# A change to a kernel

A Trainium2 kernel in Tile. Each change is traced through the code before it is run; then its result is given, and at the end why.

## The inputs

The reference program's inputs, by name, type and shape:

~~~text
x: float32 [4, 8, 512, 512]
L0_conv_Wq: float32 [512, 512]
L0_conv_bnq_g: float32 [512]
L0_conv_bnq_b: float32 [512]
L0_conv_bnq_m: float32 [512]
L0_conv_bnq_v: float32 [512]
L0_conv_Wk: float32 [512, 512]
L0_conv_bnk_g: float32 [512]
L0_conv_bnk_b: float32 [512]
L0_conv_bnk_m: float32 [512]
L0_conv_bnk_v: float32 [512]
L0_conv_Wv: float32 [512, 512]
L0_conv_bnv_g: float32 [512]
L0_conv_bnv_b: float32 [512]
L0_conv_bnv_m: float32 [512]
L0_conv_bnv_v: float32 [512]
L0_conv_Wp: float32 [512, 512]
L0_conv_bnp_g: float32 [512]
L0_conv_bnp_b: float32 [512]
L0_conv_bnp_m: float32 [512]
L0_conv_bnp_v: float32 [512]
L0_conv_bias_table: float32 [1023, 8]
L0_conv_gate_scale: float32 [512]
L0_conv_gate_shift: float32 [512]
L1_conv_w: float32 [8, 1, 13, 13]
L2_conv_weight: float32 [8, 8, 3, 3]
L2_conv_bias: float32 [8]
L3_conv_weight: float32 [8, 8, 3, 3]
L3_conv_bias: float32 [8]
~~~

## The kernel

This version passes the check below. Parts that the changes do not touch are left out, as marked.

~~~python
import math
from contextlib import ExitStack
import numpy as np
import concourse.bass as bass
import concourse.tile as tile
from concourse import bass_isa, mybir
from concourse._compat import with_exitstack
from concourse.masks import make_identity
F32 = mybir.dt.float32
BF16 = mybir.dt.bfloat16
F16 = mybir.dt.float16
F32R = mybir.dt.float32r
F8 = mybir.dt.float8e4
AF = mybir.ActivationFunctionType
ALU = mybir.AluOpType
AX = mybir.AxisListType
PSUM = bass.MemoryType.PSUM
P = 128
T, B, N, D, H = 4, 8, 512, 512, 8
DH = D // H
NC = N // P
SQ = 32
G = 4
PAIR = B // G
EPS = 1e-5
MAX_Q = 127.0
ROUND = 12582912.0
K1, R1 = 13, 6
PH, NV = 4, D // 4
W1_IN, W1_OUT = 28, 16
W1_N = N // W1_OUT
X1_R, X1_U = N + 2 * R1, (D + 2 * R1) // PH
SHIFTS = 4
# ... lines 34 to 36 left out
OCT, QUAD = 8, 4
HALF, QP = P // 2, P // 4
W2_N = N // W2_ROWS
N_PREP = W2_N // 2 + 1
N_3 = W2_N // 2 + 1
LAG = 2
RING = W2_N + 2 * LAG + 5
BN = [f"L0_conv_bn{n}_{s}" for n in "qkvp" for s in "gbmv"]
COLS = BN + ["L0_conv_gate_scale", "L0_conv_gate_shift"]
def shape_constants():
# ... lines 47 to 49 left out
    ind = (group[:, None] == np.arange(G)).astype(np.float32)
    same = (group[:, None] == group[None, :]).astype(np.float32)
    slide = np.zeros((K1, PH, W1_IN + W1_OUT - 1, PH), np.float32)
    for d in range(K1):
        slide[d, np.arange(PH), W1_OUT - 1 + d, np.arange(PH)] = 1
    eye = np.zeros((P // PH, PH, SHIFTS, W1_OUT, PH), np.float32)
    for o in range(W1_OUT):
        for f in range(PH):
            eye[o + R1, (f + R1) % PH, (f + R1) // PH, o, f] = 1
    inside = (p // B != OCT - 1).astype(np.float32)[:, None]
    c128 = np.concatenate([block, same, ind, inside, eye.reshape(P, -1)], 1)
    def rows(n, first_out, slots):
        into = np.zeros((3, B, 2, n, n, B), np.float32)
        for o in range(n):
            for k in range(2):
                for i, row in enumerate(slots):
                    dy = row + k * n - (o + first_out) + 1
                    if 0 <= dy < 3:
                        into[dy, np.arange(B), k, o, i, np.arange(B)] = 1
        return into.reshape(3 * B, -1)
    c24 = np.concatenate([rows(OCT, 0, [*range(OCT - 1), -1]), rows(QUAD, 1, range(QUAD))], 1)
    return c128, slide.reshape(K1, -1), c24
@with_exitstack
def network(ctx: ExitStack, tc: tile.TileContext, i: dict, out: bass.AP):
    nc = tc.nc
    x_in = i["x"]
    x1d = [[tc.dram_tile([X1_R, PH * X1_U], F32, name=f"x1_{t}_{b}") for b in range(B)] for t in range(T)]
    x2d = [tc.dram_tile([N * B, D], F32, name=f"x2_{t}") for t in range(T)]
    const = ctx.enter_context(tc.tile_pool(name="const", bufs=1))
    small = ctx.enter_context(tc.tile_pool(name="small", bufs=2))
    block = const.tile([P, P], F32, name="block")
    nc.gpsimd.dma_start(block, i["c128"][:, :P])
    ident = const.tile([P, P], F32, name="ident")
    make_identity(nc, ident)
    n_half = PAIR * N * 2
    avg = const.tile([P, P], F32, name="avg")
    nc.vector.memset(avg, 1.0 / n_half)
    avg_quarter = const.tile([P, P], F32, name="avg_quarter")
    nc.vector.memset(avg_quarter, 0.5 / n_half)
    neg_half = const.tile([P, 4 * G], F32, name="neg_half")
    nc.vector.memset(neg_half, -0.5)
    def group_steps(stats, n_groups, n, mask, weights, psum, name, n_each=D // 2, bufs=2, then=None):
        mean, m2 = stats[:, :, :, 1], stats[:, :, :, 2]
        gs = [P, n_groups]
        buf = small.tile([P, n_groups, n], F32, tag="gbuf", name=f"gbuf_{name}")
        part_sum = small.tile(gs, F32, tag="gsum", name=f"gsum_{name}")
        m = small.tile(gs, F32, tag=f"gmean_{bufs}", name=f"gmean_{name}", bufs=bufs)
        r = small.tile(gs, F32, tag=f"grstd_{bufs}", name=f"grstd_{name}", bufs=bufs)
        masks = mask.unsqueeze(1).to_broadcast([P, n_groups, n]) if mask is not None else None
        def over_partitions(src):
            nc.vector.tensor_reduce(part_sum, src, AX.X, ALU.add)
            yield
            ps = psum.tile(gs, F32, tag="misc", name=f"gps_{name}")
            nc.tensor.matmul(ps, lhsT=weights, rhs=part_sum, start=True, stop=True)
            yield
            return ps
        if mask is None:
            nc.vector.tensor_copy(m, (yield from over_partitions(mean)))
        else:
            nc.vector.tensor_mul(buf, mean, masks)
            nc.vector.tensor_copy(m, (yield from over_partitions(buf)))
        if then is not None:
            then(m)
        nc.vector.tensor_sub(buf, mean, m.unsqueeze(2).to_broadcast([P, n_groups, n]))
        nc.vector.tensor_mul(buf, buf, buf)
        nc.vector.scalar_tensor_tensor(
            buf, m2, 1.0 / n_each, buf, op0=ALU.mult, op1=ALU.add
        )
        if mask is not None:
            nc.vector.tensor_mul(buf, buf, masks)
        nc.vector.tensor_scalar_add(r, (yield from over_partitions(buf)), EPS)
        nc.gpsimd.tensor_tensor(r, r, neg_half[:, :n_groups], op=ALU.pow)
        return m, r
    def group_stats(*args, **kwargs):
        steps = group_steps(*args, **kwargs)
        while True:
            try:
                next(steps)
            except StopIteration as end:
                return end.value
    r1 = const.tile([P, G, T], F32, name="r1")
    mr1 = const.tile([P, G, T], F32, name="mr1")
    band1d = tc.dram_tile([K1_P, W1_OUT * B * SHIFTS * PH], F32, name="band1d")
    w_sum = const.tile([P, B], F32, name="w_sum")
    def norm1(g, psum):
        m, r = group_stats(
            st1[g].rearrange("p t b c k (h z) -> p t (b c k h) z", z=3), T, PAIR * NC * 4, None,
            avg_quarter, psum, f"x1_{g}", n_each=D // 4,
        )
        nc.vector.tensor_copy(r1[:, g, :], r)
        nc.vector.tensor_mul(mr1[:, g, :], m, r)
    first = ctx.enter_context(ExitStack())
    shared = first.enter_context(tc.tile_pool(name="shared", bufs=1))
    st1 = [shared.tile([P, T, PAIR, NC, 2, 6], F32, name=f"st1_{g}") for g in range(2)] * 2
    with ExitStack() as s:
        head = layer0(
            s, tc, i, x_in, x1d, ident, block, avg, group_stats, st1, norm1, band1d, r1, w_sum, shared
        )
    def pool(name, bufs=1, **where):
        return tc.tile_pool(name=name, bufs=bufs, reuse_waits="tile", **where)
    late = ctx.enter_context(pool("late", side="right"))
    c_late = late.tile([P, P + G + 1], F32, name="c_late")
    nc.gpsimd.dma_start(c_late, i["c128"][:, P : 2 * P + G + 1])
    avg_same, ind, inside = c_late[:, :P], c_late[:, P : P + G], c_late[:, P + G :]
    nc.vector.tensor_scalar_mul(avg_same, avg_same, 1.0 / n_half)
    m2 = late.tile([P, T, G], F32, name="m2")
    r2 = late.tile([P, T, G], F32, name="r2")
    most = late.tile([P, G], F32, name="most")
    early = {
        "x": ctx.enter_context(pool("x2", 7, side="right")),
        "y": ctx.enter_context(pool("y2", 2, side="right")),
        "o": ctx.enter_context(pool("o3", 6, side="right")),
    }
    with ExitStack() as s:
        ps_1 = s.enter_context(pool("ps_2", space=PSUM))
        st2 = s.enter_context(pool("st2")).tile(
            [P, T, B, W1_N // 2 // N_PS1, 6], F32, name="st2"
        )
        layer1 = Layer1(
            s, tc, x1d, x2d, avg, group_steps, r1, mr1, st2, m2, r2, most, w_sum, head, ps_1, pool
        )
        layer1.group(0)
# ... lines 172 to 187 left out
):
    nc = tc.nc
    half_scale = 0.5 / math.sqrt(D)
    ps_mm = s.enter_context(tc.tile_pool(name="ps_mm", bufs=7, space=PSUM))
    ps_1 = s.enter_context(tc.tile_pool(name="ps_1", bufs=1, space=PSUM))
    wpool = s.enter_context(tc.tile_pool(name="w0", bufs=1))
    n_x1 = W1_N * X1_U
    wv = shared.tile([P, NC * D], F32, tag="v", name="w_v")
    wkq = shared.tile([P, max(2 * NC * D, n_x1)], F32, tag="kq", name="w_kq")
# ... lines 197 to 200 left out
    eye = shared.tile([K1_P, SHIFTS, M1], F32, name="eye")
    c_twice = {n: wpool.tile([P, D], F32, name=f"c2_{n}") for n in "vkp"}
    toep = [wpool.tile([P, H, 3, N // 2 + P], BF16, name=f"toep_{j}") for j in range(3)]
    wpT = [wpool.tile([P, NC, D], F32R, name=f"wp_{j}") for j in range(2)]
    cols = wpool.tile([P, len(COLS), NC], F32, name="cols")
    a_half = wpool.tile([P, 4, NC], F32, name="a_half")
    c_half = wpool.tile([P, 4, NC], F32, name="c_half")
    xp = s.enter_context(tc.tile_pool(name="x0", bufs=4))
    xqp = s.enter_context(tc.tile_pool(name="xq0", bufs=1))
    small0 = s.enter_context(tc.tile_pool(name="s0", bufs=4))
    x1p = s.enter_context(tc.tile_pool(name="x1p", bufs=2))
    state = s.enter_context(tc.tile_pool(name="state", bufs=1))
    work = s.enter_context(tc.tile_pool(name="work", bufs=1))
    def load_weights(n, engine):
        rows = i[f"wT_{n}"].rearrange("(q c a) e -> q a c e", c=NC, a=SQ)
        for q in range(P // SQ):
            engine.dma_start(wT[n][q * SQ : (q + 1) * SQ], rows[q])
    nc.scalar.dma_start(cols.rearrange("p a b -> p (a b)"), i["cols"])
    bn = cols[:, :16, :].rearrange("p (n s) c -> p n s c", s=4)
    def batch_norms():
        neg_half = wpool.tile([P, 4, NC], F32, name="nh0")
# ... lines 222 to 234 left out
    def as_rows_of(cols, rows):
        n = cols.shape[1]
        ps = ps_mm.tile([n, P], F32, tag="mm", name="ps_rows")
        nc.tensor.transpose(ps, cols, ident)
        nc.scalar.copy(rows[:n], ps)
        return rows[:n]
    def rows_of():
        return work.tile([P, 2, P], F32, tag="kvb", name="rows", bufs=2)
    def along_free(rows, j):
        n = rows.shape[0]
        ps = ps_mm.tile([P, D], F32, tag="mm", name="ps_free")
        for c in range(NC):
            at = NC * j + c
            nc.tensor.matmul(
                ps[:, c * P : (c + 1) * P], lhsT=ident[:n, at : at + 1].to_broadcast([n, P]),
                rhs=rows, start=True, stop=True,
            )
        return ps
    def phases(x):
        return x.rearrange("p (v g) -> p g v", g=PH)
    def prepare_in(n):
        j = "qkvp".index(n)
        scale = along_free(a_rows, j)
        for k in range(NC):
            nc.vector.tensor_mul(wT[n][:, k, :], wT[n][:, k, :], scale)
        return nc.scalar.mul(c_twice[n], along_free(c_rows, j), 2.0).ins
    n_h, n_u = N - 1, toep[0].shape[3]
    def split_bias():
        parts = tc.dram_tile([3, H * 3 * n_h], BF16, name="bias_parts")
        src = state.tile([3 * H, 2, n_h], F32, tag="h_o", name="bias_table")
        own, same = src[:, 0, :], src[:, 1, :]
        nc.vector.memset(same, 0.0)
        def rows(first):
            return bass.AP(i["table"].tensor, first * N // 2, [[2 * N - 1, H], [1, n_h]])
        for x, first in enumerate((1, 2, 0)):
            cut = slice(x * H, (x + 1) * H)
            nc.scalar.dma_start(own[cut], rows(first))
            if x > 0:
                nc.scalar.dma_start(same[cut], rows(1))
        nc.vector.tensor_sub(own, own, same)
        nc.vector.tensor_scalar_mul(own, own, math.sqrt(D))
        part = state.tile([3 * H, 3, n_h], BF16, tag="h_p", name="bias_part")
        for z in range(3):
            nc.vector.tensor_copy(part[:, z, :], own)
            if z < 2:
                nc.vector.tensor_sub(own, own, part[:, z, :])
        for x in range(3):
            nc.scalar.dma_start(
                bass.AP(
                    parts.tensor, parts.offset + x * n_h,
                    [[3 * n_h, H], [H * 3 * n_h, 3], [1, n_h]],
                ),
                part[x * H : (x + 1) * H],
            )
        return parts
    def prepare_bias(parts):
        for h in range(0, H, 2):
            for z in range(3):
                hankel = state.tile(
                    [P, 6, n_u], BF16, tag="h_o" if (h + z) % 2 else "h_p", name="hankel"
                )
                nc.scalar.dma_start(
                    hankel,
                    bass.AP(
                        parts.tensor, parts.offset + (z * H + h) * 3 * n_h,
                        [[1, P], [n_h, 6], [1, n_u]],
                    ),
                )
                nc.scalar.copy(
                    toep[z][:, h : h + 2].rearrange("p h x u -> p (h x) u"), hankel[:, :, ::-1]
                )
    def prepare_out():
        gate_scale, gate_shift = cols[:, 16, :], cols[:, 17, :]
        scale_wp = work.tile([P, 2, D], F32, tag="so8", name="scale_wp")
        scale, wp = scale_wp[:, 0, :], scale_wp[:, 1, :]
        nc.scalar.copy(scale, along_free(a_rows, 3))
        shift = ps_1.tile([P, NC], F32, tag="misc", name="shift")
        for k in range(NC):
            wp32 = work.tile([P, D], F32, tag="so", name="wp32", bufs=2)
            nc.scalar.dma_start(wp32, i["wT_p"][k * P : (k + 1) * P, :])
            for e in range(NC):
                nc.tensor.matmul(
                    shift[:, e : e + 1],
                    lhsT=wp32[:, e * P : (e + 1) * P],
                    rhs=gate_shift[:, k : k + 1],
                    start=k == 0 and e == 0,
                    stop=k == NC - 1,
                    skip_group_check=True,
                )
            nc.vector.scalar_tensor_tensor(
                wp.rearrange("p (g v) -> p g v", g=PH), phases(wp32),
                gate_scale[:, k : k + 1], phases(scale), op0=ALU.mult, op1=ALU.mult,
            )
            nc.scalar.copy(wpT[0][:, k, :], wp)
            nc.vector.tensor_sub(wp, wp, wpT[0][:, k, :].bitcast(F32))
            nc.scalar.copy(wpT[1][:, k, :], wp)
        c = c_half[:, 3, :]
        nc.vector.tensor_sub(c, shift, bn[:, 3, 2, :])
        nc.vector.tensor_mul(c, c, a_half[:, 3, :])
        nc.vector.scalar_tensor_tensor(c, bn[:, 3, 1, :], 0.5, c, op0=ALU.mult, op1=ALU.add)
        rows = rows_of()[:, 0]
        nc.scalar.mul(
            c_twice["p"].rearrange("p (g v) -> p g v", g=PH),
            phases(along_free(as_rows_of(c, rows), 0)), 2.0,
        )
    def load_x(b, t, name):
        got = []
        for c in range(NC):
            xt = xp.tile([P, D], F32, tag="x", name=f"{name}_{b}_{t}_{c}")
            nc.sync.dma_start(xt, x_in[t, b, c * P : (c + 1) * P, :])
            got.append(xt)
        return got
    def load_quarters(b, t):
        xt = xqp.tile([P, N // SQ, P], F32, tag="xq", name=f"xq_{b}_{t}")
        rows = x_in[t, b].rearrange("(j s) (q f) -> q s j f", s=SQ, f=P)
        for q in range(P // SQ):
            nc.sync.dma_start(xt[q * SQ : (q + 1) * SQ], rows[q])
        return xt
    def as_rows(xt):
        flat = xt.rearrange("p j f -> p (j f)")
        return [flat[:, c * D : (c + 1) * D] for c in range(NC)]
    def count(xt, stats, pair):
        for c in range(NC):
            nc.vector.bn_stats(stats[:, pair, c, :], xt[c])
    def norm_of(g, t, stats):
        return group_stats(
            stats.rearrange("p b c (h z) -> p (b c h) z", z=3).unsqueeze(1), 1, PAIR * NC * 2,
            None, avg, ps_1, f"x0_{g}_{t}", bufs=2 * T + 1,
        )
    def new_stats(g, t):
        return small0.tile([P, PAIR, NC, 6], F32, tag="st0", name=f"st0_{g}_{t}")
    def neuron_o(ps, j, t, spikes):
        scale, most = half_scale * 2**t, float(2**t)
        h = h_of["o"][:, j, :]
        v = work.tile([P, N], F32, tag="v", name="v_o", bufs=2)
        if t == 0:
            nc.scalar.mul(v, ps, scale)
        else:
            nc.vector.scalar_tensor_tensor(v, ps, scale, h, op0=ALU.mult, op1=ALU.add)
        nc.vector.tensor_scalar(spikes, v, most, None, op0=ALU.is_ge, saturate=False)
        if t < T - 1:
            nc.vector.scalar_tensor_tensor(h, v, most, v, op0=ALU.is_lt, op1=ALU.mult)
    def neuron_q(ps, c, t, spikes):
        a_col, c_col = a_half[:, 0, c : c + 1], c_half[:, 0, c : c + 1]
        h = h_of["q"][:, c, :]
        v = work.tile([P, N], F32, tag="v", name="v_q", bufs=2)
        if t == 0:
            nc.vector.tensor_scalar(v, ps, a_col, c_col, op0=ALU.mult, op1=ALU.add)
        else:
            nc.vector.scalar_tensor_tensor(v, ps, a_col, h, op0=ALU.mult, op1=ALU.add)
        nc.vector.tensor_scalar(spikes, v, 1.0, None, op0=ALU.is_ge, saturate=False)
        if t < T - 1:
            nc.vector.scalar_tensor_tensor(v, v, 1.0, v, op0=ALU.is_lt, op1=ALU.mult)
            nc.scalar.activation(h, v, AF.Identity, bias=c_col, scale=0.5)
    def potential(ps, n, c, t):
        before = c_twice[n] if t == 0 else h_of[n][:, c, :]
        v = work.tile([P, D], F32, tag="v", name=f"v_{n}", bufs=2)
        op = nc.vector.scalar_tensor_tensor(v, before, 0.5, ps, op0=ALU.mult, op1=ALU.add)
        potentials.append(op.ins)
        return v
    def keep(v, n, c, t):
        if t < T - 1:
            h = h_of[n][:, c, :]
            nc.vector.scalar_tensor_tensor(h, v, 1.0, v, op0=ALU.is_lt, op1=ALU.mult)
            nc.gpsimd.tensor_add(h, h, c_twice[n])
    def transposed(xt, k):
        xk = work.tile([P, N], F32, tag="xn", name="xn", bufs=5)
        nc.vector.transpose(
            xk.rearrange("p (j s) -> p j s", s=SQ), xt[:, :, k * SQ : (k + 1) * SQ]
        )
        return xk
    def new_spikes():
        return {
            "q": work.tile([P, NC, 2, N], F8, tag="q", name="q"),
            "v": work.tile([P, NC, H, 2, DH], F8, tag="vtok", name="vtok"),
            "both": work.tile([P, 2, H, 2, DH], F8, tag="both", name="both"),
            "kvb": [],
        }
    def project_in(n, c, xn, got, t):
        ps = ps_mm.tile([P, D], F32, tag="mm", name="ps_in")
        cut = slice(c * P, (c + 1) * P)
        for k in range(NC):
            lhsT, rhs = (wT["q"][:, k, cut], xn[k]) if n == "q" else (xn[k][:, cut], wT[n][:, k, :])
            mm = nc.tensor.matmul(ps, lhsT=lhsT, rhs=rhs, start=k == 0, stop=k == NC - 1)
        if n == "q":
            neuron_q(ps, c, t, got["q"][:, c, t % 2, :])
        else:
            v = potential(ps, n, c, t)
            out, own = got["k"][:, c, :], v
            if n == "v":
                out, own = got["v"][:, c, :, t % 2, :], v.rearrange("p (h e) -> p h e", e=DH)
            nc.vector.tensor_scalar(out, own, 1.0, None, op0=ALU.is_ge, saturate=False)
            keep(v, n, c, t)
        return mm.ins
    def keys_values(got, t):
        k, v, two = got["k"], got["v"], t % 2
        nc.vector.tensor_tensor(
            got["both"][:, :, :, two, :], v[:, :2, :, two, :], v[:, 2:, :, two, :], op=ALU.add,
            saturate=False,
        )
        kv = ps_mm.tile([P, NC, P], F32, tag="mm", name="ps_kv")
        for j in range(NC):
            for c in range(NC):
                nc.tensor.matmul(
                    kv[:, j, :], lhsT=k[:, c, j * P : (j + 1) * P],
                    rhs=v[:, c, 2 * j : 2 * j + 2, two, :],
                    start=j == 0 and c == 0, stop=c == NC - 1, skip_group_check=True,
                )
        kvb = work.tile([P, NC, P], F16, tag="kvb", name="kvb", bufs=2)
        nc.vector.tensor_mul(kvb, kv, block.unsqueeze(1).to_broadcast([P, NC, P]))
        got["kvb"].append(kvb)
    def attend(got, t):
        q, v, both = got["q"], *(
            got[n].rearrange("p c h t e -> p c h (t e)") for n in ("v", "both")
        )
        spikes = work.tile([P, NC, 2, N], F8, tag="so8", name="so8")
        half = N // 2
        common, own = {}, {}
        def biased(out, src, h, x, start):
            for c in range(2):
                u = P * (1 - c)
                for z in range(3):
                    nc.tensor.matmul(
                        out, lhsT=src[:, c, h, :], rhs=toep[z][:, h, x, u : u + half],
                        start=start and c == 0 and z == 0, stop=c == 1 and z == 2,
                        skip_group_check=True,
                    )
        def shared_part(j):
            common[j] = ps_mm.tile([P, 2, half], F32, tag="mm", name="ps_x")
            for two in range(2):
                biased(common[j][:, two, :], both, 2 * j + two, 0, two == 0)
        def own_part(h):
            own[h] = ps = ps_mm.tile([P, 2, half], F32, tag="mm", name="ps_own")
            nc.scalar.copy(
                ps, common[h // 2][:, h % 2, :].unsqueeze(1).to_broadcast([P, 2, half])
            )
            biased(ps[:, 0, :], v[:, 2:], h, 1, False)
            biased(ps[:, 1, :], v[:, :2], h, 2, False)
        def finish(j):
            ps = [ps_mm.tile([P, N], F32, tag="mm", name=f"ps_f{a}") for a in range(2)]
            for two in range(2):
                rows = own[2 * j + two].rearrange("p a n -> p (a n)")
                for a in range(2):
                    nc.scalar.copy(
                        ps[a][two * DH : (two + 1) * DH, :], rows[a * DH : (a + 1) * DH, :]
                    )
            for a in range(2):
                nc.tensor.matmul(
                    ps[a], lhsT=got["kvb"][a][:, j, :], rhs=q[:, j, a, :], start=False, stop=True,
                    skip_group_check=True,
                )
                neuron_o(ps[a], j, t + a, spikes[:, j, a, :])
        shared_part(0)
        own_part(0)
        for j in range(NC):
            if j + 1 < NC:
                shared_part(j + 1)
            own_part(2 * j + 1)
            if j + 1 < NC:
                own_part(2 * j + 2)
            finish(j)
        return spikes
    def project_out(so, c, xt, b, t):
        dst = x1d[t][b]
        last = D + 2 * R1 - 1
        ps = ps_mm.tile([P, D], F32, tag="mm", name="ps_out")
        tokens = work.tile([P, NC, P], F32R, tag="so", name="so", bufs=2)
        nc.scalar.copy(tokens, so[:, :, t % 2, c * P : (c + 1) * P])
        for k in range(NC):
            for z in range(2):
                nc.tensor.matmul(
                    ps, lhsT=tokens[:, k, :], rhs=wpT[z][:, k, :],
                    start=k == 0 and z == 0, stop=k == NC - 1 and z == 1,
                )
        v = potential(ps, "p", c, t)
        x1 = x1p.tile([P, PH, X1_U], F32, tag="x1", name=f"x1s_{b}_{t}_{c}")
        by_phase = xt.rearrange("p (v g) -> p g v", g=PH)
        for z in range(2):
            f, u = (2 * z + R1) % PH, (2 * z + R1) // PH
            own = x1[:, f : f + 2, u : u + NV]
            two = slice(2 * z, 2 * z + 2)
            nc.vector.scalar_tensor_tensor(
                own, v.rearrange("p (g v) -> p g v", g=PH)[:, two, :], 1.0,
                by_phase[:, two, :], op0=ALU.is_ge, op1=ALU.add,
            )
            nc.vector.bn_stats(st1[b // PAIR][:, t, b % PAIR, c, z, :], own)
        keep(v, "p", c, t)
        for f in range(PH):
            right = D + R1 + (f - R1 - D) % PH
            for first, end, mirror in ((f, R1, 2 * R1), (right, last + 1, 2 * (last - R1))):
                n = len(range(first, end, PH))
                u, fm, um = first // PH, (mirror - first) % PH, (mirror - first) // PH
                nc.gpsimd.tensor_copy(
                    x1[:, f, u : u + n], x1[:, fm, um - n + 1 : um + 1][:, ::-1]
                )
        flat = x1.rearrange("p f u -> p (f u)")
        at = R1 + c * P
        nc.gpsimd.dma_start(dst[at : at + P, :], flat)
        for n in range(R1):
            if c == 0:
                nc.scalar.dma_start(dst[n : n + 1, :], flat[R1 - n : R1 - n + 1, :])
            if c == NC - 1:
                row = P - 1 - R1 + n
                nc.scalar.dma_start(dst[X1_R - 1 - n : X1_R - n, :], flat[row : row + 1, :])
    steps = [(b, t) for b in range(B) for t in range(T)]
    last = len(steps) - 1
    norms, xs, xns = {}, {}, {}
    potentials = []
    def statistics(g, t, pair, xt):
        key = g, t
        if pair == 0:
            norms[key] = new_stats(g, t)
        count(xt, norms[key], pair)
        if pair == PAIR - 1:
            norms[key] = norm_of(g, t, norms[key])
    def transpose(n, k):
        if n <= last:
            b, t = steps[n]
            if k == 0:
                m, r = norms[b // PAIR, t]
                flat = xs[n].rearrange("p j f -> p (j f)")
                nc.vector.tensor_scalar(flat, flat, m, r, op0=ALU.subtract, op1=ALU.mult)
            xns.setdefault(n, []).append(transposed(xs[n], k))
            if k == NC - 1:
                del xs[n]
    def load(n):
        if n <= last:
            xs[n] = load_quarters(*steps[n])
    def next_group(n):
        g, j = divmod(n + 1, PAIR * T)
        if g + 1 < G:
            t, pair = divmod(j, PAIR)
            statistics(g + 1, t, pair, load_x((g + 1) * PAIR + pair, t, "xs"))
    def start_layer1():
        band = shared.tile([K1_P, W1_OUT, B, SHIFTS, PH], F32, tag="v", name="band1")
        nc.sync.dma_start(band.rearrange("p r c s o -> p (r c s o)"), band1d)
        x = shared.tile([K1_P, W1_N, X1_U], F32, tag="kq", name="x1_0_0")
        load_image(nc, x, x1d[0][0])
        bt = shared.tile([K1_P, SHIFTS, M1], F32, name="bt_0_0")
        image_bands(nc, bt, band, 0, r1[:, 0, 0:1], eye)
        return band, eye, x, bt
    normed = batch_norms()
    rows = rows_of()
    a_rows = as_rows_of(a_half.rearrange("p n c -> p (n c)"), rows[:, 0])
    c_rows = as_rows_of(c_half[:, :3, :].rearrange("p n c -> p (n c)"), rows[:, 1])
    with tc.issue_after(normed):
        load(0)
        statistics(0, 0, 0, as_rows(xs[0]))
        statistics(0, 0, 1, load_x(1, 0, "xs"))
        for n in "vkq":
            load_weights(n, nc.sync)
        bias_parts = split_bias()
    for k in range(NC):
        transpose(0, k)
    prepare_in("v")
    first = []
    h_of = {n: state.tile([P, NC, N], F32, tag=f"h_{n}", name=f"h_{n}") for n in "vkq"}
    for n in range(last + 3):
        done = n - 2
        if done >= 0:
            b, t = steps[done]
            if done % 2 == 0:
                with tc.issue_after(did) if done == 0 else ExitStack():
                    so = attend(spikes, t)
            residual = load_x(b, t, "xr")
            if done == last - 1:
                head = start_layer1()
        if n <= last:
            if n % 2 == 0:
                spikes = new_spikes()
            spikes["k"] = work.tile([P, NC, D], F8, tag="k", name="k")
            g, j = divmod(n, PAIR * T)
            if n > 0:
                load(n + 1)
            if j == 2 and g > 0:
                norm1(g - 1, ps_1)
            if g == 0 and 0 < n < T - 1:
                statistics(0, n + 1, 0, as_rows(xs[n + 1]))
                statistics(0, n + 1, 1, load_x(1, n + 1, "xs"))
            if n > 0:
                next_group(n - 1)
        for a, name in enumerate("vkq"):
            for c in range(NC):
                if n <= last:
                    did = project_in(name, c, xns[n], spikes, steps[n][1])
                if (n, name, c) == (0, "v", 0):
                    first += [prepare_in("k"), did, potentials[0]]
                    with ExitStack() as behind:
                        for op in first:
                            behind.enter_context(tc.issue_after(op))
                        load(1)
                        statistics(0, 1, 0, as_rows(xs[1]))
                        statistics(0, 1, 1, load_x(1, 1, "xs"))
                if done >= 0 and a < 2 and c % 2:
                    project_out(so, 2 * a + c // 2, residual[2 * a + c // 2], b, t)
                if a == 2 and c % 2:
                    transpose(n + 1, c // 2)
            if name == "k" and n <= last:
                keys_values(spikes, steps[n][1])
        if n <= last:
            del xns[n]
        for k in range(2, NC):
            transpose(n + 1, k)
        if n == 0:
            with ExitStack() as behind:
                for op in first:
                    behind.enter_context(tc.issue_after(op))
                prepare_bias(bias_parts)
                prepare_out()
                next_group(-1)
                bands1(tc, i, band1d, w_sum, eye, ps_mm, state)
            for name in "op":
                h_of[name] = state.tile([P, NC, N], F32, tag=f"h_{name}", name=f"h_{name}")
    return head
def bands1(tc, i, band1d, w_sum, eye, psum, state):
    nc = tc.nc
    n_s = SHIFTS * PH
    n_w, n_p = K1 + 2 * (PH - 1), K1 * PH
    scratch = state.tile([P, 2 * P + B * n_w + PH * n_p + B], F32, tag="h_p", name="bands1")
    at = 0
    def part(n_part, n):
        nonlocal at
        at += n
        return scratch[:n_part, at - n : at]
    zeros, band = part(K1_P, P), part(n_p, P)
    w1 = part(K1, B * n_w).rearrange("k (c d) -> k c d", c=B)
    c13 = part(K1, PH * n_p).rearrange("k (f j) -> k f j", f=PH)
    rows = part(K1, B)
    nc.scalar.dma_start(
        c13, i["c13"].rearrange("k (f j) -> k f j", f=PH)[:, :, (W1_OUT - 1) * PH :][:, :, :n_p]
    )
    nc.vector.memset(w1, 0.0)
    taps = w1[:, :, PH - 1 : PH - 1 + K1]
    nc.scalar.dma_start(taps, i["w1"].rearrange("k (c d) -> k c d", c=B))
    nc.scalar.dma_start(
        eye.rearrange("p s m -> p (s m)"), i["c128"][:K1_P, i["c128"].shape[1] - SHIFTS * M1 :]
    )
    nc.vector.memset(zeros, 0.0)
    rest = band1d.rearrange("p (r m) -> p r m", r=W1_OUT)
    nc.scalar.dma_start(rest, zeros.unsqueeze(1).to_broadcast([K1_P, W1_OUT, P]))
    ps = psum.tile([n_p, P], F32, tag="mm", name="ps_band")
    for f in range(PH):
        nc.tensor.matmul(
            ps, lhsT=c13[:, f, :], rhs=w1[:, :, f : f + n_s], start=f == 0, stop=f == PH - 1
        )
    nc.vector.tensor_copy(
        band.rearrange("p (m o) -> p m o", o=PH), ps.rearrange("p (m o) -> p m o", o=PH)[:, :, ::-1]
    )
    row = W1_OUT * P
    nc.scalar.dma_start(
        bass.AP(band1d.tensor, band1d.offset, [[row, n_p], [PH * row + P, W1_OUT], [1, P]]),
        band.unsqueeze(1).to_broadcast([n_p, W1_OUT, P]),
    )
    nc.vector.tensor_reduce(rows, w1, AX.X, ALU.add)
    nc.vector.memset(zeros[:K1, :], 1.0)
    ps = psum.tile([P, B], F32, tag="mm", name="ps_sum")
    nc.tensor.matmul(ps, lhsT=zeros[:K1, :], rhs=rows, start=True, stop=True)
    nc.vector.tensor_copy(w_sum, ps)
def load_image(nc, xt, src):
    row, n_half = PH * X1_U, W1_N // 2
    for w0 in (0, n_half):
        nc.sync.dma_start(
            xt[:, w0 : w0 + n_half, :],
            bass.AP(
                src.tensor, src.offset + w0 * W1_OUT * row,
                [[X1_U, K1_P], [W1_OUT * row, n_half], [1, X1_U]],
            ),
        )
def image_bands(nc, bt, band, b, r, eye):
    for z in range(SHIFTS):
        split = [x.rearrange("p (r o) -> p r o", o=PH) for x in (bt[:, z, :], eye[:, z, :])]
        nc.vector.scalar_tensor_tensor(
            split[0], band[:, :, b, z, :], r[:K1_P], split[1], op0=ALU.mult, op1=ALU.add
        )
class Layer1:
# ... lines 710 to 719 left out
        self.xp = s.enter_context(pool("x1", 3))
# ... lines 721 to 723 left out
    def image(self, g, b, t, off):
        nc = self.nc
        n_half = W1_N // 2
# ... lines 727 to 729 left out
        else:
            xt = self.xp.tile([K1_P, W1_N, X1_U], F32, tag="x", name=f"x1_{b}_{t}")
            load_image(nc, xt, self.x1d[t][b])
            bt = self.bp.tile([K1_P, SHIFTS, M1], F32, tag="bt", name=f"bt_{b}_{t}")
            image_bands(nc, bt, self.band, b, self.r1[:, g, t : t + 1], self.eye)
        xo = self.op.tile([P, n_half // N_PS1, N_PS1 * NV], F32, tag="xo", name=f"xo1_{b}_{t}")
        for a in range(n_half // N_PS1):
            ps = self.ps_c.tile([P, N_PS1 * NV], F32, tag="conv", name="ps_conv1")
# ... lines 738 to 758 left out
        dst = self.x2d[t]
# ... lines 760 to 769 left out
    def group(self, g):
        nc = self.nc
        n_a = W1_N // 2 // N_PS1
        self.ends[g] = [
            self.bp.tile([P, T, PAIR, n_a], F32, tag=name, name=f"{name}_{g}") for name in ("hi", "lo")
        ]
        for b in range(g * PAIR, (g + 1) * PAIR):
            off = self.bp.tile([P, T], F32, tag="off", name=f"off_{b}")
# ... lines 778 to 787 left out
        steps = self.group_steps(
            self.st2[:, :, g * PAIR : (g + 1) * PAIR].rearrange(
                "p t b k (h z) -> p t (b k h) z", z=3
            ),
            T, PAIR * n_a * 2, None, self.avg, self.ps_1, f"x2_{g}",
        )
# ... lines 794 to 811 left out
def weights23(tc, i, pool, early, ps_1, ident, inside):
    nc = tc.nc
    def col(name, n=1):
        return pool.tile([P, n], F32, name=name)
# ... lines 816 to 818 left out
    into = early["x"].tile([P, 2, D], F32, tag="x", name="into2")
    into2 = into.rearrange("p n d -> p (n d)")[:n_taps, :n2]
    nc.scalar.dma_start(into2, i["c24"][:, :n2])
    parts = early["y"].tile([P, 2, D], F32, tag="y", name="parts")
# ... lines 823 to 833 left out
    def banded(into, taps, n, band, name):
        size, n_c = n * B, taps.shape[1]
        for k in range(2):
            ps = ps_1.tile([P, n, n_c], F32, tag="misc", name=f"ps_{name}")
# ... lines 838 to 849 left out
    band3 = pool.tile([P, 2, 4, QP], F32, name="band3")
    banded(into3, w3, QUAD, band3, "band3")
    w["band3"] = band3[:, :, :3, :]
    w["sum3"] = pool.tile([P, 2, QP], F32, name="sum3")
# ... lines 854 to 856 left out
    wall = early["y"].tile([P, 2, D], F32, tag="y", name="wall")
# ... lines 858 to 866 left out
    w["band2"] = band2 = pool.tile([P, 3, 3, HALF], BF16, name="band2")
    banded(into2, w2, OCT, band2, "band2")
    nc.vector.tensor_scalar_mul(band2[:, 2], band2[:, 0], inside)
    w["xq"] = [pool.tile([P, 2, PH + 2, NV], BF16, name=f"xq_{j}") for j in range(3)]
    for xq in w["xq"]:
        nc.gpsimd.memset(xq, 0.0)
    w["st3"] = [pool.tile([P, W2_N, 6], F32, name=f"st3_{j}") for j in range(2)]
    w["sums"] = [pool.tile([P, 2, W2_N], F32, name=f"sums_{j}") for j in range(2)]
# ... lines 875 to 880 left out
):
# ... lines 882 to 886 left out
    one = wpool.tile([P, 1], F32, name="most_1")
    nc.vector.tensor_reduce(one, most, AX.X, ALU.max)
    ps = ps_1.tile([1, P], F32, tag="misc", name="ps_most")
    nc.tensor.transpose(ps, one, ident)
    top = wpool.tile([1, 1], F32, name="top")
# ... lines 892 to 894 left out
    ones = wpool.tile([1, P], F32, name="ones_1")
    nc.vector.memset(ones, 1.0)
    ps = ps_1.tile([P, 1], F32, tag="misc", name="ps_top")
    nc.tensor.matmul(ps, lhsT=ones, rhs=top, start=True, stop=True)
    sx = wpool.tile([P, 1], F32, name="sx")
# ... lines 900 to 902 left out
    for mine, src in ((w["m"], m2), (w["r"], r2)):
        own = wpool.tile([P, T, G], F32, tag="own", name="own")
# ... lines 905 to 910 left out
    x3 = s.enter_context(pool("x3")).tile([P, RING, PH + 2, NV], F32, name="x3")
    free, slots, edged = list(range(RING)), {}, set()
    ahead, ready = {}, {}
    def rows_of(t, row, n, n_p):
        src = x2d[t]
        return bass.AP(
            src.tensor, src.offset + row * B * D, [[D, n_p], [W2_ROWS * B * D, n], [1, D]]
        )
    def load(t, p):
        ahead[t, p] = xt = early["x"].tile([P, 2, D], F32, tag="x", name=f"x2_{t}_{p}")
        first = 2 * p * W2_ROWS
# ... lines 922 to 936 left out
    def part_of(p):
        return (slice(QP, HALF), slice(0, 1)) if p == N_PREP - 1 else (slice(0, P), slice(0, 2))
    def tiles_apart(t, p):
        tiles = part_of(p)[1]
        return [slice(j, j + 1) for j in range(2)] if (t, p) == (0, 0) else [tiles]
    def normalise(t, p):
        own = part_of(p)[0]
        x = ahead.pop((t, p))
        y = early["y"].tile([P, 2, D], F32, tag="y", name="y2")
# ... lines 946 to 962 left out
        xq = w["xq"][(t * N_PREP + p) % 3]
# ... lines 964 to 974 left out
    def per(t):
        return 4 if t == 0 else 2
    def token(weights, at):
        ps = ps_1.tile([P, 1], F32, tag="misc", name="token")
        own = weights[at:, :]
        nc.tensor.matmul(
            ps[: P - at, :], lhsT=own, rhs=own[:, :1], start=True, stop=True,
            tile_position=(at, 0),
        )
    def products2(ps, t, k, dx, last):
        halves = [slice(a * HALF, (a + 1) * HALF) for a in range(2)]
        for a, half in enumerate(halves):
# ... lines 987 to 999 left out
    def layer2(t, p):
        for k in (2 * p, 2 * p + 1) if p < N_PREP - 1 else (W2_N,):
            if k < W2_N:
                open2[k] = ps_2.tile([P, D], F32, tag="conv2", name="ps_conv2")
# ... lines 1004 to 1017 left out
    def evict2(t, k, ps):
        x = ready[t, k // 2][0][:, k % 2, :]
        slots[t, k] = free.pop(0)
# ... lines 1021 to 1029 left out
        if summed:
            square = wpool.tile([P, D], BF16, tag="square", name="square")
# ... lines 1032 to 1039 left out
    def norm3(t):
# ... lines 1041 to 1045 left out
        stats = st3.rearrange("p (a n) z -> p a n z", n=n)[:, :, 1:, :]
# ... lines 1047 to 1058 left out
        zero = wpool.tile([P, 1], F32, tag="zero", name="zero")
        pad = wpool.tile([P, PH + 2, NV], F32, tag="pad", name="pad")
        band = wpool.tile([P, 2, 3, QP], F32, tag="band", name="band_t")
        const = wpool.tile([P, 1], F32, tag="const", name="const")
        def padding(m):
            nc.vector.tensor_sub(zero, m, w["b2"])
            nc.gpsimd.tensor_copy(
                pad.rearrange("p g v -> p (g v)"), zero.to_broadcast([P, (PH + 2) * NV])
            )
        norms[t] = zero, band, const, pad
# ... lines 1069 to 1073 left out
        scaled = wpool.tile([P, 1], F32, tag="scaled", name="scaled")
# ... lines 1075 to 1077 left out
        ps = ps_1.tile([P, 1], F32, tag="misc", name="ps_const")
# ... lines 1079 to 1087 left out
    def banks3(i):
        got, first_low = [], QUAD * (N_3 - 2) + 2
        if i < N_3 - 1:
            first = QUAD * (i - 1) + 2
            got.append([(q, c) for c, q in enumerate(range(first, first + QUAD)) if q >= -1])
        k = N_3 - 2 + i
        got.append([(QUAD * k + c, c) for c in range(QUAD) if QUAD * k + c >= first_low])
        return got
    def quad_of(t, q):
        k, g = divmod(q, QUAD)
        if 0 <= k < W2_N:
            return x3[g * QP : (g + 1) * QP, slots[t, k]], g
        return norms[t][3][g * QP : (g + 1) * QP], g
    def edge(t, i):
        zero = norms[t][0]
        for quads in banks3(i):
            for q, _ in quads:
                for k in (q // QUAD, (q + 1) // QUAD):
                    if 0 <= k < W2_N and (t, k) not in edged:
                        edged.add((t, k))
                        flat = x3[:, slots[t, k]].rearrange("p g v -> p (g v)")
                        n = (PH + 2) * NV
                        nc.gpsimd.tensor_copy(flat[:, 0 : n : n - 1], zero.to_broadcast([P, 2]))
    def products3(banks, n, dx, last):
        t, i = divmod(n, N_3)
        band = norms[t][1]
# ... lines 1114 to 1125 left out
    def layer3(n):
        t, i = divmod(n, N_3)
        if n < T * N_3:
# ... lines 1129 to 1131 left out
            open3[n] = [
                space.tile([P, D], F32, tag=tag, name=f"ps_{tag}") for _ in banks3(i)
# ... lines 1134 to 1144 left out
    def evict3(t, i, banks):
        const = norms[t][2]
        for ps, quads in zip(banks, banks3(i)):
            o = early["o"].tile([P, D], F32, tag="o", name="o3")
# ... lines 1149 to 1168 left out
        free.extend(slots.pop((t, k)) for k in done_with)
    n_all = T * N_PREP
    norms, norm = {}, iter(())
# ... lines 1172 to 1193 left out
def kernel(**inputs):
# ... lines 1195 to 1199 left out
    arrays = {
# ... lines 1201 to 1207 left out
        "b2": np.tile(a["L2_conv_bias"], W2_ROWS)[:, None],
        "b3": np.tile(a["L3_conv_bias"], W2_ROWS)[:, None],
# ... lines 1210 to 1215 left out
    aps = {
        k: nc.dram_tensor(f"in_{k}", v.shape, F32, kind="ExternalInput").ap()
        for k, v in arrays.items()
    }
    out = nc.dram_tensor("out_0", (T, B, N, D), F32, kind="ExternalOutput").ap()
    with tile.TileContext(nc) as tc:
        network(tc, aps, out)
    got = run_bass_kernel_spmd(nc, [{f"in_{k}": v for k, v in arrays.items()}], core_ids=[0])
    return got.results[0]["out_0"]
~~~

## The check

Each version is built for the chip and then run in the instruction-level simulator with its race detector on. The run must end, and the outputs must be finite and agree with the reference within bounds. A version can fail by a data race, a semaphore race, a deadlock, NaN or inf, wrong values, a read of memory that it has not written, or a refusal by the build. The simulator fills memory that was never written with NaN and refuses most reads of bytes that still belong to an earlier tile. Tile gives a tile its slot at its first write; tiles of one tag take their slots in the order in which the code first writes them, while other ready work may be reordered; a deadlock over slots is found when the kernel is built.

## Change 1, to the kernel above

~~~diff
--- before.py
+++ after.py
@@ -84,20 +84,22 @@
     n_half = PAIR * N * 2
     avg = const.tile([P, P], F32, name="avg")
     nc.vector.memset(avg, 1.0 / n_half)
-    avg_quarter = const.tile([P, P], F32, name="avg_quarter")
-    nc.vector.memset(avg_quarter, 0.5 / n_half)
     neg_half = const.tile([P, 4 * G], F32, name="neg_half")
     nc.vector.memset(neg_half, -0.5)
-    def group_steps(stats, n_groups, n, mask, weights, psum, name, n_each=D // 2, bufs=2, then=None):
+    def group_steps(
+        stats, n_groups, n, mask, weights, psum, name, n_each=D // 2, bufs=2, then=None, share=None
+    ):
         mean, m2 = stats[:, :, :, 1], stats[:, :, :, 2]
         gs = [P, n_groups]
-        buf = small.tile([P, n_groups, n], F32, tag="gbuf", name=f"gbuf_{name}")
+        buf = small.tile([P, n_groups, n], F32, tag="gbuf", name=f"gbuf_{name}", bufs=1)
         part_sum = small.tile(gs, F32, tag="gsum", name=f"gsum_{name}")
         m = small.tile(gs, F32, tag=f"gmean_{bufs}", name=f"gmean_{name}", bufs=bufs)
         r = small.tile(gs, F32, tag=f"grstd_{bufs}", name=f"grstd_{name}", bufs=bufs)
         masks = mask.unsqueeze(1).to_broadcast([P, n_groups, n]) if mask is not None else None
         def over_partitions(src):
             nc.vector.tensor_reduce(part_sum, src, AX.X, ALU.add)
+            if share is not None:
+                nc.vector.tensor_scalar_mul(part_sum, part_sum, share)
             yield
             ps = psum.tile(gs, F32, tag="misc", name=f"gps_{name}")
             nc.tensor.matmul(ps, lhsT=weights, rhs=part_sum, start=True, stop=True)
@@ -134,7 +136,7 @@
     def norm1(g, psum):
         m, r = group_stats(
             st1[g].rearrange("p t b c k (h z) -> p t (b c k h) z", z=3), T, PAIR * NC * 4, None,
-            avg_quarter, psum, f"x1_{g}", n_each=D // 4,
+            avg, psum, f"x1_{g}", n_each=D // 4, share=0.5,
         )
         nc.vector.tensor_copy(r1[:, g, :], r)
         nc.vector.tensor_mul(mr1[:, g, :], m, r)
@@ -303,15 +305,20 @@
                 nc.scalar.copy(
                     toep[z][:, h : h + 2].rearrange("p h x u -> p (h x) u"), hankel[:, :, ::-1]
                 )
-    def prepare_out():
+    def load_out():
+        rows = []
+        for k in range(NC):
+            rows.append(xp.tile([P, D], F32, tag="x", name=f"wp32_{k}"))
+            nc.scalar.dma_start(rows[k], i["wT_p"][k * P : (k + 1) * P, :])
+        return rows
+    def prepare_out(wp_rows):
         gate_scale, gate_shift = cols[:, 16, :], cols[:, 17, :]
         scale_wp = work.tile([P, 2, D], F32, tag="so8", name="scale_wp")
         scale, wp = scale_wp[:, 0, :], scale_wp[:, 1, :]
         nc.scalar.copy(scale, along_free(a_rows, 3))
         shift = ps_1.tile([P, NC], F32, tag="misc", name="shift")
         for k in range(NC):
-            wp32 = work.tile([P, D], F32, tag="so", name="wp32", bufs=2)
-            nc.scalar.dma_start(wp32, i["wT_p"][k * P : (k + 1) * P, :])
+            wp32 = wp_rows[k]
             for e in range(NC):
                 nc.tensor.matmul(
                     shift[:, e : e + 1],
@@ -382,7 +389,7 @@
             nc.vector.tensor_scalar(v, ps, a_col, c_col, op0=ALU.mult, op1=ALU.add)
         else:
             nc.vector.scalar_tensor_tensor(v, ps, a_col, h, op0=ALU.mult, op1=ALU.add)
-        nc.vector.tensor_scalar(spikes, v, 1.0, None, op0=ALU.is_ge, saturate=False)
+        nc.vector.tensor_scalar(spikes, v, 1.0, None, op0=ALU.is_ge)
         if t < T - 1:
             nc.vector.scalar_tensor_tensor(v, v, 1.0, v, op0=ALU.is_lt, op1=ALU.mult)
             nc.scalar.activation(h, v, AF.Identity, bias=c_col, scale=0.5)
@@ -405,7 +412,7 @@
         return xk
     def new_spikes():
         return {
-            "q": work.tile([P, NC, 2, N], F8, tag="q", name="q"),
+            "q": work.tile([P, NC, 2, N], F16, tag="q", name="q"),
             "v": work.tile([P, NC, H, 2, DH], F8, tag="vtok", name="vtok"),
             "both": work.tile([P, 2, H, 2, DH], F8, tag="both", name="both"),
             "kvb": [],
@@ -426,12 +433,14 @@
             nc.vector.tensor_scalar(out, own, 1.0, None, op0=ALU.is_ge, saturate=False)
             keep(v, n, c, t)
         return mm.ins
-    def keys_values(got, t):
-        k, v, two = got["k"], got["v"], t % 2
+    def add_halves(got, t):
+        v, two = got["v"], t % 2
         nc.vector.tensor_tensor(
             got["both"][:, :, :, two, :], v[:, :2, :, two, :], v[:, 2:, :, two, :], op=ALU.add,
             saturate=False,
         )
+    def keys_values(got, t):
+        k, v, two = got["k"], got["v"], t % 2
         kv = ps_mm.tile([P, NC, P], F32, tag="mm", name="ps_kv")
         for j in range(NC):
             for c in range(NC):
@@ -485,6 +494,7 @@
                 )
                 neuron_o(ps[a], j, t + a, spikes[:, j, a, :])
         shared_part(0)
+        keys_values(got, t + 1)
         own_part(0)
         for j in range(NC):
             if j + 1 < NC:
@@ -498,7 +508,8 @@
         dst = x1d[t][b]
         last = D + 2 * R1 - 1
         ps = ps_mm.tile([P, D], F32, tag="mm", name="ps_out")
-        tokens = work.tile([P, NC, P], F32R, tag="so", name="so", bufs=2)
+        tag, n_bufs = ("xn", 5) if b == B - 1 and t >= T - 2 else ("so", 1)
+        tokens = work.tile([P, NC, P], F32R, tag=tag, name="so", bufs=n_bufs)
         nc.scalar.copy(tokens, so[:, :, t % 2, c * P : (c + 1) * P])
         for k in range(NC):
             for z in range(2):
@@ -530,23 +541,27 @@
         flat = x1.rearrange("p f u -> p (f u)")
         at = R1 + c * P
         nc.gpsimd.dma_start(dst[at : at + P, :], flat)
-        for n in range(R1):
-            if c == 0:
-                nc.scalar.dma_start(dst[n : n + 1, :], flat[R1 - n : R1 - n + 1, :])
-            if c == NC - 1:
-                row = P - 1 - R1 + n
-                nc.scalar.dma_start(dst[X1_R - 1 - n : X1_R - n, :], flat[row : row + 1, :])
+        row = PH * X1_U
+        if c == 0:
+            mirror = bass.AP(dst.tensor, dst.offset + (R1 - 1) * row, [[-row, R1], [1, row]])
+            nc.gpsimd.dma_start(mirror, flat[1 : R1 + 1, :])
+        if c == NC - 1:
+            mirror = bass.AP(dst.tensor, dst.offset + (X1_R - 1) * row, [[-row, R1], [1, row]])
+            nc.gpsimd.dma_start(mirror, flat[P - 1 - R1 : P - 1, :])
     steps = [(b, t) for b in range(B) for t in range(T)]
     last = len(steps) - 1
-    norms, xs, xns = {}, {}, {}
+    norms, xs, xns, due = {}, {}, {}, []
     potentials = []
-    def statistics(g, t, pair, xt):
+    def statistics(g, t, pair, xt, later=False):
         key = g, t
         if pair == 0:
             norms[key] = new_stats(g, t)
         count(xt, norms[key], pair)
         if pair == PAIR - 1:
-            norms[key] = norm_of(g, t, norms[key])
+            if later:
+                due.append(key)
+            else:
+                norms[key] = norm_of(g, t, norms[key])
     def transpose(n, k):
         if n <= last:
             b, t = steps[n]
@@ -564,7 +579,7 @@
         g, j = divmod(n + 1, PAIR * T)
         if g + 1 < G:
             t, pair = divmod(j, PAIR)
-            statistics(g + 1, t, pair, load_x((g + 1) * PAIR + pair, t, "xs"))
+            statistics(g + 1, t, pair, load_x((g + 1) * PAIR + pair, t, "xs"), later=True)
     def start_layer1():
         band = shared.tile([K1_P, W1_OUT, B, SHIFTS, PH], F32, tag="v", name="band1")
         nc.sync.dma_start(band.rearrange("p r c s o -> p (r c s o)"), band1d)
@@ -583,7 +598,6 @@
         statistics(0, 0, 1, load_x(1, 0, "xs"))
         for n in "vkq":
             load_weights(n, nc.sync)
-        bias_parts = split_bias()
     for k in range(NC):
         transpose(0, k)
     prepare_in("v")
@@ -611,6 +625,9 @@
             if g == 0 and 0 < n < T - 1:
                 statistics(0, n + 1, 0, as_rows(xs[n + 1]))
                 statistics(0, n + 1, 1, load_x(1, n + 1, "xs"))
+            while due:
+                g, t_due = due.pop()
+                norms[g, t_due] = norm_of(g, t_due, norms[g, t_due])
             if n > 0:
                 next_group(n - 1)
         for a, name in enumerate("vkq"):
@@ -629,8 +646,10 @@
                     project_out(so, 2 * a + c // 2, residual[2 * a + c // 2], b, t)
                 if a == 2 and c % 2:
                     transpose(n + 1, c // 2)
+                if (a, c) == (2, 2) and n <= last and n % 2 == 0:
+                    keys_values(spikes, steps[n][1])
             if name == "k" and n <= last:
-                keys_values(spikes, steps[n][1])
+                add_halves(spikes, steps[n][1])
         if n <= last:
             del xns[n]
         for k in range(2, NC):
@@ -639,10 +658,12 @@
             with ExitStack() as behind:
                 for op in first:
                     behind.enter_context(tc.issue_after(op))
-                prepare_bias(bias_parts)
-                prepare_out()
+                wp_rows = load_out()
+                prepare_bias(split_bias())
                 next_group(-1)
-                bands1(tc, i, band1d, w_sum, eye, ps_mm, state)
+        if n == 1:
+            prepare_out(wp_rows)
+            bands1(tc, i, band1d, w_sum, eye, ps_mm, state)
             for name in "op":
                 h_of[name] = state.tile([P, NC, N], F32, tag=f"h_{name}", name=f"h_{name}")
     return head
~~~

### Trace

1. The diff in order.
- `avg_quarter` goes. `group_steps` gains `share`, and the `small` tag `gbuf` drops to `bufs=1`.
- `norm1` takes `avg` with `share=0.5`.
- New `load_out` puts four `wp32_k` tiles in `xp`, tag `x`. `prepare_out` reads those instead of tag `so`.
- `q` spikes become F16, and `saturate=False` goes from their write.
- `keys_values` splits off `add_halves`. Even steps run it at `(a, c) == (2, 2)`, odd ones inside `attend`.
- `tokens` uses tag `so` with 1 buffer, or `xn` with 5 at the end.
- Mirror rows go out in two gpsimd DMAs with a negative DRAM step.
- Statistics of the next group may defer their norm through `due`.
- `split_bias` moves to the end of n = 0. `prepare_out`, `bands1` and the allocation of `h_o`, `h_p` move to the end of n = 1. `load_out` stays at n = 0.

2. `share`: the old weight was 0.5/n_half on both matmuls. Now `part_sum` is halved and the weight is 1/n_half. Both passes of `over_partitions` halve, so mean and variance keep their values. `gbuf` with one buffer: each `buf` is last read by the second reduce of its own call. `Layer1` drives `group_steps` as a generator, and part of that is left out, but nothing printed keeps a `buf` past its call.

3. F16 `q`: the rhs is now F16 against F16 `kvb`, and 0 and 1 are exact. The tile grows from 4·2·512 = 4096 to 8192 bytes per partition. One `so` buffer (2048), `avg_quarter` (512) and one `gbuf` go. Net growth is near 1 KiB; several tiles are left out, so no total can be formed.

4. `keys_values` order. For pair n = 0, 1: at n = 0 `(2, 2)` it reads `k` of step 0 and appends `kvb` 0. At n = 1 the dict gets a new `k`, whose slot waits for those reads, already traced. At n = 2 `attend(spikes, 0)` runs before `new_spikes()`, so `keys_values(got, 1)` sees `k` of step 1 and `two` = 1. The list is [0, 1] before `finish(0)`. The operands match.

5. Mirrors. c = 0: destination rows 5, 4, ..., 0 take `flat` rows 1..6. The old code sent `flat[6 - n]` to row n, so row 5 took row 1: equal. c = 3: the destination runs from X1_R−1 downward, and the sources 121..126 match `row = P - 1 - R1 + n`. Values agree.

6. Tag `kvb`, 2 buffers. `rows` holds one slot until its last read, `along_free(a_rows, 3)` in `prepare_out`, now at n = 1. `kvb` of step 0 takes the other. `rows_of()` in `prepare_out` comes after that last read in the code and reuses the first slot. `kvb` of step 1 follows at n = 2 and waits for the second `rows` tile, which nothing in `attend` feeds. No cycle over this tag.

7. Tag `x`: can the four loads held across an iteration block others? The pool is `xp = ... tile_pool(name="x0", bufs=4)`. First writes in code order from the end of n = 0:
- `load_out()`: `wp32_0..3`, all four slots.
- `next_group(-1)`: divmod(0, 8) = (0, 0), so `load_x(2, 0, "xs")`: four tiles, each needing a `wp32_k` to be released.
- n = 1: the condition `g == 0 and 0 < n < T - 1` holds (0 < 1 < 3), so `load_x(1, 2, "xs")`: four tiles behind those of (2, 0).
- n = 1: `next_group(0)`, `load_x(3, 0, "xs")`.
The `wp32_k` are read only in `prepare_out(wp_rows)`, under `if n == 1`, after the main loops of n = 1. Waiting alone is no deadlock, since other ready work may go ahead. The question is whether `prepare_out` needs something that waits behind these loads.

8. What `prepare_out` needs. `along_free(a_rows, 3)` takes a `mm` bank. The `mm` tiles before it at n = 1 are those of `project_in` for step 1. They read `xns[1]`, transposed at n = 0 from norms (0, 1), whose `load_x(1, 1)` precedes `load_out`. These clear. `scale_wp` in `so8` has no earlier user outstanding.

9. Next, `shift = ps_1.tile([P, NC], F32, tag="misc")`. `ps_1` has `bufs=1`, so one slot serves the tag. First writes in code order at n = 1: `statistics(0, 2, 1, load_x(1, 2, "xs"))` leaves `later` False, hence `norm_of(0, 2, ...)` at once. That writes `gps_x0_0_2` twice in `misc`, for the mean and for the variance. `shift` is written after both.
- The first `gps_x0_0_2` matmul needs `part_sum`, reduced from the (0, 2) statistics. These include `count` over the four tiles `xs_1_2_c`.
- `xs_1_2_0` needs a slot of tag `x` after `xs_2_0_0..3` have had theirs. `xs_2_0_0` needs a `wp32` released.
- `wp32_0` is released after its matmuls into `shift` and the `scalar_tensor_tensor` of `prepare_out`.
- Those matmuls need `misc`, which goes first to `gps_x0_0_2`.

10. Does a line break that ring? The `due` path does not: `due` is empty at n = 1, since pair 1 of group 1 comes only in `next_group(0)`, and the (0, 2) call does not use it. `xs[2]` comes from `xqp`, but pair 1 of (0, 2) does come from `xp`. Reordering does not help, since first writes of one tag keep code order in both `x` and `misc`. In the old code each `wp32` sat in tag `so`, and `prepare_out` stood before `next_group(-1)` and before the norm of (0, 2), so no such wait existed. The ring stays closed: `wp32_0` → `shift` → `gps_x0_0_2` → `xs_1_2` → `xs_2_0` → `wp32_0`.

11. Remaining places, briefly. `split_bias` and `prepare_bias` share the tags `h_o` and `h_p`, with the parts written before the hankel reads in code. `h_of["o"]` and `h_of["p"]` exist before n = 2, when `attend` and `project_out` first use them. `bands1` still precedes `norm1` and `start_layer1`. The late `tokens` in `xn` are 2048 bytes, as is `xn`. None of these fails ahead of the ring.

12. Weighing. Values and operands trace clean. The slot cycle of steps 7 to 10 rests wholly on printed lines and does not depend on a schedule. It should be found when the kernel is built, as a deadlock over slots. A space refusal stays possible but has no evidence. The forecast is a deadlock.

Verdict before the run: it deadlocks (chance of passing: 4 in 100).

### Result

The version deadlocked.

~~~text
DeadlockException: Deadlock detected!
Tile xs_2_0_0_522 (needed by I-523, InstDMACopy from kernel.py::351) is waiting for a slot of tag 'x' of pool 'x0' (bufs=4); all of that tag's slots are held by wp32_0_459, wp32_1_461, wp32_2_463, wp32_3_465.
Tile xq_0_3_1050 (needed by I-1051, InstDMACopy from kernel.py::358) is waiting for a slot of tag 'xq' of pool 'xq0' (bufs=1); all of that tag's slots are held by xq_0_2_536.
If the tiles on a line above must be live at the same time, raise bufs= for their tag or give some of them another tag.
  line 1242, in kernel: with tile.TileContext(nc) as tc:
~~~

## Trying a fix

Steps 7 to 10 found the first line: `xs_2_0_0_522` waits on `wp32_0_459` to `wp32_3_465`. In the second, `xq_0_2_536`, awaiting its norm, blocks `xq_0_3_1050`. `shift` must precede `gps_x0_0_2` in `misc`, so `prepare_out` has to be traced before the n = 1 statistics.

~~~diff
--- before.py
+++ after.py
@@ -662,5 +662,5 @@
                 prepare_bias(split_bias())
                 next_group(-1)
-        if n == 1:
+        if n == 0:
             prepare_out(wp_rows)
             bands1(tc, i, band1d, w_sum, eye, ps_mm, state)
~~~

`shift` now takes `misc` before `gps_x0_0_2`, so the `wp32` tiles drain and `xs_2_0` and `xs_1_2` follow. The full-bank `project_in` matmuls of n = 1 also come again between the partial-bank writes of `prepare_out` and `bands1` and the `start=False` matmuls of `attend`, whose seeds need set written-bits. Remaining risks are the SBUF total with F16 `q`, the negative-step mirror DMAs and left-out users of `gbuf`. A pass is more likely than not. Chance of passing: 77 in 100.

The patched version was refused by the build.

~~~text
ValueError: I-1166: neuron-cc cannot compile the DMA traced at kernel.py:547. Its destination access pattern on x1_0_0_57 is [[-524, 6], [1, 524]] ([step, count] in elements, after Bass reshaped it to match the other side), starting at element 2620. Dim 0 has a step of -524, and only a later dim may step backwards through DRAM. Issue one DMA for each step of dim 0, or copy in forward order and reorder afterwards (a matmul with a flipped identity reverses the partitions of finite values).
  line 1244, in kernel: got = run_bass_kernel_spmd(nc, [{f"in_{k}": v for k, v in arrays.items()}], core_ids=[0])
~~~

### A second try, on top of the first

The first fault is gone: no slot deadlock is reported, and the build now refuses a DMA that the first message hid. The pattern on `x1_0_0_57` is the `c == 0` `mirror` of `project_out`: `PH * X1_U` = 4 · 131 = 524, the start is (`R1` − 1) · 524 = 2620, and dim 0 is `[-row, R1]` = [-524, 6]. The change replaced one-row DMAs by this descending destination, and dim 0 may not step backwards through DRAM. The `c == NC - 1` pattern, from row `X1_R - 1` downward, has the same slip. A repair has to send each mirrored row forward. Reversing partitions first would need another tile and matmul, so one DMA for each row is smaller. The queue of GpSimd, which the change chose, stays.

~~~diff
--- before.py
+++ after.py
@@ -542,11 +542,10 @@
         at = R1 + c * P
         nc.gpsimd.dma_start(dst[at : at + P, :], flat)
-        row = PH * X1_U
-        if c == 0:
-            mirror = bass.AP(dst.tensor, dst.offset + (R1 - 1) * row, [[-row, R1], [1, row]])
-            nc.gpsimd.dma_start(mirror, flat[1 : R1 + 1, :])
-        if c == NC - 1:
-            mirror = bass.AP(dst.tensor, dst.offset + (X1_R - 1) * row, [[-row, R1], [1, row]])
-            nc.gpsimd.dma_start(mirror, flat[P - 1 - R1 : P - 1, :])
+        for n in range(R1):
+            if c == 0:
+                nc.gpsimd.dma_start(dst[n : n + 1, :], flat[R1 - n : R1 - n + 1, :])
+            if c == NC - 1:
+                row = P - 1 - R1 + n
+                nc.gpsimd.dma_start(dst[X1_R - 1 - n : X1_R - n, :], flat[row : row + 1, :])
     steps = [(b, t) for b in range(B) for t in range(T)]
     last = len(steps) - 1
~~~

Each destination is now one forward row of 524 elements, with the row pairs of the passing kernel, so both refused patterns vanish. The refusal came after the tile context closed, which suggests that slots and space fit. The new risk is a longer run of small DMAs on the queue of GpSimd. A race or wrong values could still be hidden, since no run has begun; the traced operands and the restored order of full-bank matmuls speak against that. Chance of passing: 86 in 100.

The patched version passed the check.

The run confirms that both patches together pass the check; the patched version was not run on a chip. They cure both faults, but give up `prepare_out` and `bands1` at the end of n = 1 and the one mirror DMA for each edge. "has to be traced before" is too strong: by the same slot order, `load_out()` after `next_group(n - 1)` at n = 1 would also break the ring, though that was not run. It would leave `prepare_out` and `bands1` directly before `attend`, so the written-bits question would stay open there. The written-bits argument was not tested alone. "both refused patterns" goes too far: the message refuses only the `c == 0` pattern, and the other has the same negative step in the printed code.

## Why change 1 failed

The deciding rule comes from the check's slot order: first writes of one tag keep code order, so a tile may not stay held until a reader whose own slot goes first to work queued behind it. The `misc` link of the ring is in no message. It rests on that rule and on printed lines, and the run with only the first patch bears it out, since no deadlock was reported. Before the change, each `wp32` sat in tag `so`, and `prepare_out` was traced before `next_group(-1)` and the norm of (0, 2).

The second rule comes from the build: the outermost dimension of a DMA's pattern in DRAM may not step backwards, although a later one may. The one-row DMAs of the old loop had no negative step, since the Python loop carried the reversal.

On a chip. The build stops while the instructions are being ordered, so no program exists and nothing reaches a chip.

The trace in hindsight. The forecast of a deadlock was right. Steps 7 to 10 decided it, and they hold. The message shows the first link of the ring; the other links rest on printed lines. The `xq_0_3` line was not predicted, but it follows from the same ring.

Step 5 compared the rows of the mirror DMAs and found the values equal, but did not ask whether the build accepts a descending destination, and step 12 named a space refusal as the one that stayed possible. The first build stopped while ordering instructions, so the refusal showed only once the ring was gone. No step asked which written-bits the moved `prepare_out` and `bands1` leave in the banks that the seeded tiles of `attend` take next, so the statement of step 12 that values trace clean was not established for change 1 alone. Step 2 left part of `Layer1` unseen, and step 3 could form no space total. The patched version ran with the `share`, F16 `q` and `keys_values` lines in it and passed, which agrees with steps 2 to 4 without testing each hunk alone.

To carry over. When preloaded tiles move into a tag that other loads use and their reader moves an iteration later, list every first write of that tag in between, and check whether the reader needs a slot, here the single `misc` one, that first goes to work fed by those loads. When a loop of DMAs becomes one DMA, check besides the rows whether the build accepts the sign of each step.
